# A change to a kernel

A Trainium2 kernel in raw Bass. Each change is traced through the code before it is run; then its result is given, and at the end why.

## The inputs

The reference program's inputs, by name, type and shape:

~~~text
L0_attn_x: float32 [4, 1024, 256]
L0_attn_norm_scale: float32 [256]
L0_attn_w_in: float32 [256, 1024]
L0_attn_conv_w: float32 [4, 1, 512]
L0_attn_conv_b: float32 [512]
L0_attn_A_log: float32 [512, 16]
L0_attn_D: float32 [512]
L0_attn_w_xproj: float32 [512, 48]
L0_attn_w_dt: float32 [16, 512]
L0_attn_b_dt: float32 [512]
L0_attn_w_out: float32 [512, 256]
L0_ffn_norm_weight: float32 [256]
L0_ffn_router_w: float32 [8, 256]
L0_ffn_sw1: float32 [256, 1024]
L0_ffn_sb1: float32 [1024]
L0_ffn_sw2: float32 [1024, 256]
L0_ffn_sb2: float32 [256]
L0_ffn_ew1: float32 [8, 256, 1024]
L0_ffn_eb1: float32 [8, 1024]
L0_ffn_ew2: float32 [8, 1024, 256]
L0_ffn_eb2: float32 [8, 256]
~~~

## The kernel

This version passes the check below. Parts that the changes do not touch are left out, as marked.

~~~python
from contextlib import ExitStack
import concourse.bass as bass
from concourse import mybir
ALU = mybir.AluOpType
ACT = mybir.ActivationFunctionType
F32 = mybir.dt.float32
I32 = mybir.dt.int32
U32 = mybir.dt.uint32
AX_X = mybir.AxisListType.X
ds = bass.ds
P = 128
TC = 512
NSUB = TC // P
class Chain:
    def __init__(self, eng, sem):
        self.eng, self.sem, self.before, self.n = eng, sem, 0, 0
    def start(self, before):
        self.before, self.n = before, 0
# ... lines 19 to 24 left out
def build(nc, x, norm_scale, w_in, conv_w, conv_b, A_log, D_skip, w_xproj, w_dt, b_dt, w_out,
          norm_weight, router_w, sw1, sb1, sw2, sb2, ew1, eb1, ew2, eb2, out):
    NB, L, D = x.shape
    T = NB * L
    NT = T // TC
    HALVES = L // TC
    NSUBS = T // P
    DI = w_in.shape[1] // 2
    CH = DI // P
    N = A_log.shape[1]
    R = w_dt.shape[0]
    K = conv_w.shape[0]
    DC = D // P
    E, H = eb1.shape
    HC = H // P
    O = ew2.shape[2]
    TOPK = 2
    MC = 2 * CH
# ... lines 43 to 66 left out
    with ExitStack() as whole:
        def sem(name):
            return whole.enter_context(nc.semaphore(name))
        def alloc(ctx):
            return lambda name, shape, dt=F32: ctx.enter_context(nc.sbuf_tensor(name, shape, dt))
        sb = alloc(whole)
        xall = sb("xall", [P, NSUBS, D])
        ident = sb("ident", [P, P])
# ... lines 75 to 85 left out
        psP = whole.enter_context(nc.psum_tensor("psP", [P, 2, TC], F32))
        def vec(name, i=0):
            a = vec_at[name] + i
            return vecs[:, a:a + 1]
# ... lines 90 to 100 left out
        xr = sb("xr", [P, NSUB, D])
        xnT = sb("xnT", [P, DC, TC])
        xraw = sb("xraw", [P, 2, CH, TC + K - 1])
        xs = sb("xs", [P, CH, TC])
        res = sb("res", [P, 2, CH, TC])
        delta = sb("delta", [P, 2, CH, TC])
        u = sb("u", [P, 2, CH, TC])
        spe = sb("spe", [P, CH, TC])
        spr = sb("spr", [P, CH, TC])
        proj = sb("proj", [R + 2 * N, TC])
        NX = 3
        X = sb("X", [P, NX, CH, TC])
# ... lines 113 to 171 left out
        gat = sb("gat", [P, 2, NSUB, TOPK, D])
# ... lines 173 to 175 left out
        fin = sb("fin", [P, 2, NSUB, D])
# ... lines 177 to 182 left out
        s_setup = sem("s_setup")
        s_ssq = sem("s_ssq")
        xr_ready = sem("xr_ready")
        p_full = sem("p_full")
        p_free = [sem(f"p_free{i}") for i in range(2)]
# ... lines 188 to 193 stand in the diff
        sp_link = sem("sp_link")
        delta_ready = sem("delta_ready")
        u_ready = sem("u_ready")
        bx_ready = sem("bx_ready")
        dA_ready = sem("dA_ready")
# ... lines 199 to 241 left out
        slots4_ready = sem("slots4_ready")
        gathered = [sem(f"gathered{i}") for i in range(2)]
        v4_ready = sem("v4_ready")
        sq4_ready = sem("sq4_ready")
        f_link = sem("f_link")
# ... lines 247 to 267 stand in the diff
            if not isinstance(count, int) or count > 0:
                eng.wait_ge(sem, count)
        def stage1_over(eng):
            for i in range(2):
                eng.wait_ge(p_free[i], NT * USES // 2)
        def stage3_over(eng):
            for i in range(2):
                eng.wait_ge(eo_out[i], 16 * (NBLK // 2))
# ... lines 276 to 278 left out
        SETUP = 3 + K * CH + CH + 1
        UBC = [len(range(i, N, NBC)) for i in range(NBC)]
        @block.gpsimd
        def _(pool):
            nc.gpsimd.memset(ident[:], 0.0).then_inc(s_const, 1)
            nc.gpsimd.memset(tri[:], 1.0).then_inc(s_const, 1)
            nc.gpsimd.memset(ones[:], 1.0).then_inc(s_const, 1)
            pool.wait_ge(s_const, 3)
            nc.gpsimd.affine_select(out=ident[:], in_=ident[:], compare_op=ALU.not_equal, fill=1.0, base=0,
# ... lines 288 to 304 stand in the diff
                pool.wait_ge(bc_here[n % NBC], tile_count(b, half, 16 * UBC[n % NBC], 16 * (n // NBC + 1)))
                after(pool, y_acc, tile_count(b, half, N, n - NX + 1 if n >= NX else 0))
# ... lines 307 to 320 stand in the diff
            nc.gpsimd.memset(base[:, 0, :], 0.0).then_inc(s_c2, 1)
            nc.gpsimd.iota(region[:], pattern=[[REGION, E]], base=0, channel_multiplier=0,
                           allow_small_or_imprecise_dtypes=True).then_inc(s_c2, 1)
            nc.gpsimd.iota(blk_no[:], pattern=[[1, NBLK]], base=0, channel_multiplier=0,
                           allow_small_or_imprecise_dtypes=True).then_inc(s_c2, 1)
            pool.wait_ge(s_c2, 5)
            nc.gpsimd.affine_select(out=lower[:], in_=lower[:], compare_op=ALU.is_gt, fill=0.0, base=0,
                                    pattern=[[1, E], [-1, E]], channel_multiplier=0).then_inc(s_c2, 1)
            def one_pass(k):
                pool.wait_ge(nrm_ready, k + 1)
                pool.wait_ge(slots_ready, k + 1)
                settled(pool)
                for j in range(TOPK):
                    for s in range(NSUB):
                        nc.gpsimd.indirect_dma_start(
                            out=rows_dram, out_offset=bass.IndirectOffsetOnAxis(ap=slots_now[:, j, s:s + 1], axis=0),
                            in_=nrm[:, s, :], in_offset=None).then_inc(scattered, 16)
            one_pass(0)
            with pool.Fori(1, NT) as k:
                one_pass(k)
            def gather(b, half):
                pool.wait_ge(slots4_ready, b * HALVES + (half + 1))
# ... lines 343 to 350 left out
            def one_pass(b):
                for half in range(HALVES):
                    gather(b, half)
            one_pass(0)
            with pool.Fori(1, NB) as b:
                one_pass(b)
        @block.sync
        def _(sp):
            sp.dma_start(xall[:], xt.rearrange("(t p) d -> p t d", p=P)).then_inc(s_x, 16)
            for name, src, n in vec_parts:
                sp.dma_start(vrows[vec_at[name]:vec_at[name] + n, :], src).then_inc(s_w1, 16)
            sp.dma_start(A_s[:], A_log.rearrange("(c p) n -> p c n", p=P)).then_inc(s_w1, 16)
            sp.dma_start(w_in_s[:], w_in.rearrange("(c p) n -> p c n", p=P)).then_inc(s_w1, 16)
            sp.dma_start(w_xp_s[:], w_xproj.rearrange("(c p) n -> p c n", p=P)).then_inc(s_w1, 16)
# ... lines 365 to 385 stand in the diff
            sp.dma_start(sw2_s[:], sw2.rearrange("(c p) n -> p c n", p=P)).then_inc(s_w2, 16)
            sp.dma_start(sb2_s[:], sb2.rearrange("(a n) -> a n", a=1).broadcast_to([P, O])).then_inc(s_w2, 16)
            for e in range(E):
                sp.dma_start(ew1_s[:, e], ew1[e].rearrange("(c p) n -> p c n", p=P)).then_inc(s_w3, 16)
                sp.dma_start(ew2_s[:, e], ew2[e].rearrange("(c p) n -> p c n", p=P)).then_inc(s_w3, 16)
            sp.wait_ge(s_c2, 6)
            for i in range(SPARE):
                sp.dma_start(rows_dram[E * REGION + i * P:E * REGION + (i + 1) * P, :], zero[:]).then_inc(zeroed, 16)
            sp.wait_ge(table_ready, 1)
            with sp.Fori(0, E) as e:
                row = sp.value_load(tail_row[0:1, ds(e, 1)], min_val=0, max_val=(E - 1) * REGION + T)
                sp.dma_start(rows_dram[ds(row, P), :], zero[:]).then_inc(zeroed, 16)
            sp.wait_ge(zeroed, 16 * (SPARE + E))
            sp.wait_ge(scattered, 16 * TOPK * NSUBS)
            sp.dma_start(eb2_s[:], eb2.rearrange("(a e) n -> a e n", a=1).broadcast_to([P, E, O])).then_inc(s_eb2, 16)
            def load_block(i, par):
                row = sp.value_load(block_row[0:1, ds(i, 1)], min_val=0, max_val=ROWS - P)
                sp.dma_start(xb[:, par, :], rows_dram[ds(row, P), :]).then_inc(xb_here[par], 16)
            def store_block(i, par):
                sp.wait_ge(eo_ready, i + 1)
                sp.dma_start(eo_dram[ds(i * P, P), :], eo[:, par, :]).then_inc(eo_out[par], 16)
            for i in range(2):
                load_block(i, i)
            def one_pass(t):
                for par in range(2):
                    sp.wait_ge(T_done, t * 2 + (par + 1))
                    load_block(t * 2 + (par + 2), par)
                    store_block(t * 2 + par, par)
# ... lines 414 to 418 left out
            def one_pass(b):
                for half in range(HALVES):
                    sp.wait_ge(fin_ready, b * HALVES + (half + 1))
                    sp.dma_start(ot.rearrange("(t p) d -> p t d", p=P)[:, ds(b * (HALVES * NSUB) + half * NSUB, NSUB), :],
                                 fin[:, half]).then_inc(out_done[half], 16)
            one_pass(0)
            with sp.Fori(1, NB) as b:
                one_pass(b)
            for half in range(HALVES):
                sp.wait_ge(out_done[half], 16 * NB)
        @block.scalar
        def _(act):
            act.wait_ge(s_x, 16)
            for t in range(NSUBS):
                ins = nc.scalar.activation(spe[:, 0, 0:D], xall[:, t, :], ACT.Square,
                                           accum_out=rstd1[:, t:t + 1]).then_inc(s_ssq, 1)
                act.wait_ge(s_ssq, t + 1)
            act.wait_ge(s_setup, 1)
            nc.scalar.activation(rstd1[:], rstd1[:], ACT.Sqrt).then_inc(s_ssq, 1)
            act.wait_ge(s_w1, W1_DMAS * 16)
            nc.scalar.activation(A_s[:], A_s[:], ACT.Exp).then_inc(s_ssq, 1)
# ... lines 440 to 479 stand in the diff
                v = n * CH + c
# ... lines 481 to 495 stand in the diff
                                 ACT.Copy).then_inc(rwT_ready, 1)
            def one_pass(k):
                act.wait_ge(v_ready, k * 2 + 1)
                nc.scalar.activation(sc[:, 1, :], sc[:, 0, :], ACT.Sqrt).then_inc(sq_ready, 1)
                act.wait_ge(x2_ready, k + 1)
                for s in range(NSUB):
                    nc.scalar.activation(junk[:], xall[:, k * NSUB + s, :], ACT.Square,
                                         accum_out=sc[:, 3, s:s + 1]).then_inc(ss_ready, 1)
                    act.wait_ge(ss_ready, k * NSUB + (s + 1))
                act.wait_ge(v_ready, k * 2 + 2)
                nc.scalar.activation(sc[:, 5, :], sc[:, 4, :], ACT.Sqrt).then_inc(sq_ready, 1)
                for d in range(DC):
                    act.wait_ge(tr_full, k * DC + (d + 1))
                    nc.scalar.activation(nT[:, d, :], psA[:, d, :], ACT.Copy,
                                         scale=vec("norm_weight", d)).then_inc(nT_ready, 1)
                act.wait_ge(logit_full, k + 1)
                nc.scalar.activation(prob[:], psA[:, 0, 0:NSUB * E].rearrange("p (s e) -> p s e", s=NSUB),
                                     ACT.Exp, scale=-1.0).then_inc(prob_ready, 1)
                for m in range(HC):
                    act.wait_ge(h_full, k * HC + (m + 1))
                    after(act, o_done, k * HC + max(m - 1, 0))
                    nc.scalar.activation(hT2[:, m % NH, :], psP[:, m % 2, :], ACT.Relu,
                                         bias=vec("sb1", m)).then_inc(relu_done, 1)
# ... lines 519 to 521 left out
            def scale_rows(i, par):
                act.wait_ge(T_done, i + 1)
                for d in range(DC):
                    ins = nc.scalar.activation(nTb[:, par, d, :], psP[:, 0, d * P:(d + 1) * P], ACT.Copy,
                                               scale=vec("norm_weight", d))
                ins.then_inc(nTb_ready, 1)
            def relu(i, par):
                act.wait_ge(hb_ready, i + 1)
                nc.scalar.activation(hT[:, par], hT[:, par], ACT.Relu).then_inc(hr_ready, 1)
            for i in range(2):
                scale_rows(i, i)
            def one_pass(t):
                for par in range(2):
                    relu(t * 2 + par, par)
                    scale_rows(t * 2 + (par + 2), par)
# ... lines 537 to 541 left out
            def one_pass(b):
                for half in range(HALVES):
                    act.wait_ge(v4_ready, b * HALVES + (half + 1))
                    nc.scalar.activation(scf[:, half, 1, :], scf[:, half, 0, :], ACT.Sqrt).then_inc(sq4_ready, 1)
            one_pass(0)
            with act.Fori(1, NB) as b:
                one_pass(b)
        @block.vector
        def _(dve):
            dve.wait_ge(s_ssq, NSUBS)
            nc.vector.tensor_scalar(rstd1[:], rstd1[:], 1.0 / D, 1e-5, ALU.mult, ALU.add).then_inc(s_setup, 1)
# ... lines 553 to 555 left out
            nc.vector.tensor_scalar(A_s[:], A_s[:], -1.0, None, ALU.mult).then_inc(s_setup, 1)
            dve.wait_ge(s_vecs, 1)
            for i in range(K * CH):
                nc.vector.tensor_scalar(convd[:, i, :], ident[:], vec("conv_w", i), None, ALU.mult).then_inc(s_setup, 1)
            for c in range(CH):
# ... lines 561 to 568 stand in the diff
                ins.then_inc(xr_ready, 1)
# ... lines 570 to 575 stand in the diff
                nc.vector.tensor_tensor_scan(X[:, n % NX, c, :], psA[:, c % 2, :], X[:, n % NX, c, :], start,
                                             ALU.mult, ALU.add).then_inc(scan_done, 1)
            def keep_state(b, half, n):
                dve.wait_ge(scan_done, tile_count(b, half, N * CH, (n + 1) * CH))
                nc.vector.tensor_copy(carry[:, :, n:n + 1], X[:, n % NX, :, TC - 1:TC]).then_inc(carry_done, 1)
            def output_step(b, half, n):
                dve.wait_ge(scan_done, tile_count(b, half, N * CH, (n + 1) * CH))
                if half == 0:
                    dve.wait_ge(carry_done, b * N + (n + 1))
                nc.vector.tensor_tensor(X[:, n % NX], X[:, n % NX],
                                        bc[:, n % NBC, 1:2, :].broadcast_to([P, CH, TC]),
                                        ALU.mult).then_inc(hc_ready, 1)
            def step(b, half, n):
                dve.wait_ge(bx_ready, tile_count(b, half, N, n + 1))
                if half and n == 0:
                    dve.wait_ge(carry_done, b * N + N)
                for c in range(CH):
                    scan(b, half, n, c)
                    if c == 0 and n and half == 0:
                        keep_state(b, half, n - 1)
                    if c == 1 and n:
# ... lines 597 to 626 stand in the diff
            link = Chain(dve, d_link)
            def tile2(k):
                rows = xall[:, ds(k * NSUB, NSUB), :]
                def row(s):
                    return xall[:, k * NSUB + s, :]
# ... lines 632 to 639 left out
                nc.vector.tensor_scalar(sc[:, 0, :], mv[:, :, 1], 1e-5, None, ALU.add).then_inc(v_ready, 1)
                dve.wait_ge(sq_ready, k * 2 + 1)
                link.done(nc.vector.reciprocal(sc[:, 2, :], sc[:, 1, :])).wait()
                for s in range(NSUB):
                    ins = nc.vector.tensor_scalar(row(s), row(s), mv[:, s, 0:1], sc[:, 2, s:s + 1],
                                                  ALU.subtract, ALU.mult)
                ins.then_inc(x2_ready, 1)
                dve.wait_ge(ss_ready, k * NSUB + NSUB)
                nc.vector.tensor_scalar(sc[:, 4, :], sc[:, 3, :], 1.0 / D, 1e-8, ALU.mult, ALU.add).then_inc(v_ready, 1)
# ... lines 649 to 657 left out
                link.done(nc.vector.tensor_scalar(prob[:], prob[:], 1.0, None, ALU.add)).wait()
# ... lines 659 to 663 left out
                link.done(nc.vector.tensor_tensor(cme[:], cme[:], lower[:].unsqueeze(1).broadcast_to([P, NSUB, E, E]),
                                                  ALU.mult)).wait()
                link.done(nc.vector.tensor_tensor(cmp[:], cmp[:], cme[:], ALU.add)).wait()
                link.done(nc.vector.tensor_reduce(rank[:], cmp[:], AX_X, ALU.add)).wait()
# ... lines 668 to 674 left out
                for s in range(NSUB):
                    link.done(nc.vector.tensor_tensor(base[:, s + 1, :], base[:, s, :],
                                                      psA[:, 1, (NSUB + s) * E:(NSUB + s + 1) * E], ALU.add)).wait()
                link.done(nc.vector.tensor_tensor(slot[:], base[:, 0:NSUB, :],
                                                  psA[:, 1, 0:NSUB * E].rearrange("p (s e) -> p s e", s=NSUB),
                                                  ALU.add)).wait()
# ... lines 681 to 686 left out
                link.done(nc.vector.tensor_reduce(picked[:], pick[:], AX_X, ALU.add)).wait()
                nc.vector.tensor_copy(slots_now[:], picked[:, TOPK:]).then_inc(slots_ready, 1)
                link.done(nc.vector.tensor_copy(rows_of[:, :, ds(k * NSUB, NSUB)], picked[:, TOPK:]))
                link.done(nc.vector.tensor_tensor(sc[:, 0, :], picked[:, 0], picked[:, 1], ALU.add)).wait()
                link.done(nc.vector.tensor_scalar(sc[:, 0, :], sc[:, 0, :], 1e-6, None, ALU.add)).wait()
                link.done(nc.vector.reciprocal(sc[:, 0, :], sc[:, 0, :])).wait()
                link.done(nc.vector.tensor_tensor(wts[:, :, ds(k * NSUB, NSUB)], picked[:, 0:TOPK],
                                                  sc[:, 0:1, :].broadcast_to([P, TOPK, NSUB]), ALU.mult)).wait()
                dve.wait_ge(o_done, k * HC + HC)
                nc.vector.tensor_tensor(rows, rows, psY[:, :, 0:O], ALU.add).then_inc(acc_done, 1)
            def one_pass(k):
                link.start(k * LINKS2)
                tile2(k)
                assert link.n == LINKS2, link.n
# ... lines 701 to 705 left out
            link.done(nc.vector.tensor_scalar(nblk[:], count, 1.0 / P, (P - 1) / (2.0 * P), ALU.mult, ALU.add)).wait()
# ... lines 707 to 731 left out
            link.done(nc.vector.tensor_tensor(past, past, shift[:, 2:3, :].broadcast_to(many), ALU.mult)).wait()
            link.done(nc.vector.tensor_reduce(shifts[:], past, AX_X, ALU.add)).wait()
# ... lines 734 to 742 left out
            def add_b1(i, par, e):
                dve.wait_ge(HT_done, i + 1)
                bias = vecs[:, ds(e * HC + vec_at["eb1"], HC)].unsqueeze(2).broadcast_to([P, HC, P])
                nc.vector.tensor_tensor(hT[:, par], psY[:, 0:2, :].rearrange("p a (c t) -> p (a c) t", t=P), bias,
                                        ALU.add).then_inc(hb_ready, 1)
            def add_b2(i, par, turn, e):
                dve.wait_ge(B_done, i + 1)
                after(dve, eo_out[par], turn * 16)
                nc.vector.tensor_tensor(eo[:, par, :], psP[:, 1, 0:O], eb2_s[:, e, :], ALU.add).then_inc(eo_ready, 1)
# ... lines 752 to 758 left out
            def one_pass(t):
                for par in range(2):
                    block3(t * 2 + par, par, t)
# ... lines 762 to 767 left out
            def hand_slots(b, half):
                nc.vector.tensor_copy(slots4[:, half], slots[:, :, ds(b * (HALVES * NSUB) + half * NSUB, NSUB)]).then_inc(
                    slots4_ready, 1)
            def tile4(b, half):
# ... lines 772 to 787 left out
                nc.vector.tensor_scalar(scf[:, half, 0, :], mvf[:, half, :, 1], 1e-5, None, ALU.add).then_inc(v4_ready, 1)
                dve.wait_ge(sq4_ready, b * HALVES + (half + 1))
# ... lines 790 to 796 left out
            for half in range(HALVES):
                hand_slots(0, half)
            def one_pass(b):
                link4.start(b * (HALVES * LINKS4))
                for half in range(HALVES):
                    tile4(b, half)
                    hand_slots(b + 1, half)
                assert link4.n == HALVES * LINKS4, link4.n
            one_pass(0)
            with dve.Fori(1, NB - 1) as b:
                one_pass(b)
            link4.start((NB - 1) * (HALVES * LINKS4))
            for half in range(HALVES):
                tile4(NB - 1, half)
        @block.tensor
        def _(pe):
            pe.wait_ge(s_const, 5)
# ... lines 814 to 842 stand in the diff
                    ins = nc.tensor.matmul(dst, convd[:, j * CH + c, :], xraw[:, half, c, j:j + TC],
# ... lines 844 to 861 stand in the diff
                    nc.tensor.matmul(psY[:, c, :], skipd[:, c, :], xs[:, c, :], start=True, stop=False)
            def add_state(b, half, n):
                pe.wait_ge(hc_ready, tile_count(b, half, N, n + 1))
                for c in range(CH):
                    ins = nc.tensor.matmul(psY[:, c, :], ident[:], X[:, n % NX, c, :],
                                           start=False, stop=(n == N - 1))
                ins.then_inc(y_acc, 1)
# ... lines 869 to 898 stand in the diff
                ins = nc.tensor.transpose(psA[:, 0, d * E:(d + 1) * E], rw[:, d * P:(d + 1) * P], ident[0:E, 0:E])
            ins.then_inc(rwT_full, 1)
            pe.wait_ge(rwT_ready, 1)
            def up(k, m):
                after(pe, relu_done, k * HC + max(m - 1, 0))
                for d in range(DC):
                    ins = nc.tensor.matmul(psP[:, m % 2, :], sw1_s[:, d, m * P:(m + 1) * P], nT[:, d, :],
                                           start=(d == 0), stop=(d == DC - 1))
                ins.then_inc(h_full, 1)
            def down(k, m):
                pe.wait_ge(relu_done, k * HC + (m + 1))
                if m == 0:
                    after(pe, acc_done, k)
                for s in range(NSUB):
                    ins = nc.tensor.matmul(psY[:, s, 0:O], hT2[:, m % NH, s * P:(s + 1) * P], sw2_s[:, m, :],
                                           start=(m == 0), stop=(m == HC - 1))
                ins.then_inc(o_done, 1)
            def positions(k):
# ... lines 917 to 921 left out
            def one_pass(k):
                pe.wait_ge(nrm_ready, k + 1)
                after(pe, slots_ready, k)
                for d in range(DC):
                    for s in range(NSUB):
                        ins = nc.tensor.transpose(psA[:, d, s * P:(s + 1) * P], nrm[:, s, d * P:(d + 1) * P], ident[:])
                    ins.then_inc(tr_full, 1)
                pe.wait_ge(nT_ready, k * DC + DC)
                for s in range(NSUB):
                    for d in range(DC):
                        ins = nc.tensor.matmul(psA[:, 0, s * E:(s + 1) * E], nT[:, d, s * P:(s + 1) * P], rwT[:, d, :],
                                               start=(d == 0), stop=(d == DC - 1))
                ins.then_inc(logit_full, 1)
                for m in range(HC):
                    up(k, m)
                    if m == HC // 2:
                        positions(k)
                    if m:
                        down(k, m - 1)
                down(k, HC - 1)
# ... lines 942 to 979 left out
            def one_pass(t):
                for par in range(2):
                    i = t * 2 + par
                    hidden_T(i, par)
                    expert_up(i + 1, 1 - par)
                    expert_down(i, par)
                    rows_T(i + 2, par, t + 1)
# ... lines 987 to 1012 left out
~~~

## The check

Each version is built for the chip and then run in the instruction-level simulator with its race detector on. The run must end, and the outputs must be finite and agree with the reference within bounds. A version can fail by a data race, a semaphore race, a deadlock, NaN or inf, wrong values, a read of memory that it has not written, or a refusal by the build. The simulator fills memory that was never written with NaN and refuses most reads of bytes that still belong to an earlier tile. The race detector takes semaphore waits and drains, with what follows from them, as order. Queue order serves between TensorE's matmuls and transposes, except in the row-tile case below; on another engine it does not order a compute instruction's write after an earlier compute instruction's read, whatever the distance. It also counts as data races, when nothing orders them, two engines on one PSUM bank and 32-partition quadrant, reads included; two matmuls from different row tiles of one tiling mode into one bank and quadrant; and two Pool instructions in which different Q7 cores both read or both write the same 16 partitions, the cores being counted from each operand's start partition. A wait on an engine's compute instruction covers its earlier compute instructions. Most reads of SBUF or PSUM bytes last written under another tensor's name are refused, padding included.

## Change 1, to the kernel above

~~~diff
--- before.py
+++ after.py
@@ -188,6 +188,9 @@
         xraw_ready = sem("xraw_ready")
         bcw_done = sem("bcw_done")
         bc_here = [sem(f"bc_here{i}") for i in range(NBC)]
+        xs_ready = sem("xs_ready")
+        res_ready = sem("res_ready")
+        r_ready = sem("r_ready")
         e_ready = sem("e_ready")
         l_ready = sem("l_ready")
         t1_ready = sem("t1_ready")
@@ -247,21 +250,31 @@
         fin_ready = sem("fin_ready")
         out_done = [sem(f"out_done{i}") for i in range(2)]
         block = whole.enter_context(nc.Block())
-        P_T, P_I, P_C, P_X, P_D, P_O = 0, DC, DC + MC, DC + MC + CH, DC + MC + CH + 1, DC + MC + 2 * CH + 1
-        USES = P_O + 2
+        ORDER = ([("T", d) for d in range(DC)] + [("I", m) for m in range(CH)] + [("C", c) for c in range(CH)]
+                 + [("I", CH), ("X", 0)] + [("D", c) for c in range(CH)]
+                 + [("I", m) for m in range(CH + 1, MC)] + [("O", 0), ("O", 1)])
+        USES = len(ORDER)
         assert USES % 2 == 1
-        def bank_of(half, pos):
-            return (half * USES + pos) % 2
-        def uses_before(b, half, pos):
-            return b * USES + (half * USES + pos) // 2
+        def place(half, use):
+            return (half + (use[0] == "O")) * USES + ORDER.index(use)
+        def skipped(b, half, use):
+            return 0 if isinstance(b, int) and b == 0 and half == 0 and use[0] != "O" else 1
+        def bank_of(half, use):
+            return place(half, use) % 2
+        def uses_before(b, half, use):
+            return b * USES + (place(half, use) // 2 - skipped(b, half, use))
         def tile_count(b, half, per, add=0):
             return b * (2 * per) + (half * per + add)
-        def pwait(eng, b, half, pos):
-            eng.wait_ge(p_full, tile_count(b, half, USES, pos + 1))
-            return psP[:, bank_of(half, pos), :]
-        def evacuated(eng, b, half, *positions):
-            for pos in positions:
-                eng.wait_ge(p_free[bank_of(half, pos)], uses_before(b, half, pos) + 1)
+        def pwait(eng, b, half, use):
+            eng.wait_ge(p_full, b * (2 * USES) + (place(half, use) + 1 - 2 * skipped(b, half, use)))
+            return psP[:, bank_of(half, use), :]
+        def evacuated(eng, b, half, *uses):
+            for use in uses:
+                eng.wait_ge(p_free[bank_of(half, use)], uses_before(b, half, use) + 1)
+        def following(b, half):
+            return (b, 1) if half == 0 else (b + 1, 0)
+        def previous(b, half):
+            return (b, 0) if half == 1 else (b - 1, 1)
         def settled(eng):
             eng.sem_inc(s_passed, 1)
         def after(eng, sem, count):
@@ -288,17 +301,17 @@
                                     pattern=[[-1, P]], channel_multiplier=1).then_inc(s_const, 1)
             nc.gpsimd.affine_select(out=tri[:], in_=tri[:], compare_op=ALU.is_gt, fill=0.0, base=0,
                                     pattern=[[1, P]], channel_multiplier=-1).then_inc(s_const, 1)
-            def softplus_sum(b, half):
-                dl, uu = delta[:, half], u[:, half]
+            def correct(b, half):
                 pool.wait_ge(t1_ready, tile_count(b, half, 1, 1))
                 pool.wait_ge(l_ready, tile_count(b, half, 1, 1))
-                nc.gpsimd.tensor_tensor(spe[:], spe[:], dl, ALU.subtract).then_inc(sp_link, 1)
-                nc.gpsimd.tensor_tensor(spr[:], spr[:], uu, ALU.add).then_inc(sp_link, 1)
-                pool.wait_ge(sp_link, tile_count(b, half, 2, 2))
-                nc.gpsimd.tensor_tensor(dl, spr[:], spe[:], ALU.add).then_inc(delta_ready, 1)
+                nc.gpsimd.tensor_tensor(spe[:], spe[:], delta[:, half], ALU.subtract).then_inc(sp_link, 1)
+            def softplus_sum(b, half):
+                pool.wait_ge(sp_link, tile_count(b, half, 1, 1))
+                pool.wait_ge(r_ready, tile_count(b, half, 1, 1))
+                nc.gpsimd.tensor_tensor(delta[:, half], spr[:], spe[:], ALU.add).then_inc(delta_ready, 1)
+            def input_scale(b, half):
                 pool.wait_ge(delta_ready, tile_count(b, half, 1, 1))
-                evacuated(pool, b, half, P_C + CH - 2, P_C + CH - 1)
-                nc.gpsimd.tensor_tensor(uu, dl, xs[:], ALU.mult).then_inc(u_ready, 1)
+                nc.gpsimd.tensor_tensor(u[:, half], delta[:, half], xs[:], ALU.mult).then_inc(u_ready, 1)
             def input_step(b, half, n):
                 if n == 0:
                     pool.wait_ge(u_ready, tile_count(b, half, 1, 1))
@@ -307,14 +320,21 @@
                 nc.gpsimd.tensor_tensor(X[:, n % NX], u[:, half],
                                         bc[:, n % NBC, 0:1, :].broadcast_to([P, CH, TC]),
                                         ALU.mult).then_inc(bx_ready, 1)
-            def one_pass(b):
+            def period(b, half, first=False, last=False):
+                for n in range(N):
+                    input_step(b, half, n)
+                if not last:
+                    for stage in (correct, softplus_sum, input_scale):
+                        stage(*following(b, half))
+            for stage in (correct, softplus_sum, input_scale):
+                stage(0, 0)
+            period(0, 0, first=True)
+            period(0, 1)
+            with pool.Fori(1, NB - 1) as b:
                 for half in range(HALVES):
-                    softplus_sum(b, half)
-                    for n in range(N):
-                        input_step(b, half, n)
-            one_pass(0)
-            with pool.Fori(1, NB) as b:
-                one_pass(b)
+                    period(b, half)
+            period(NB - 1, 0)
+            period(NB - 1, 1, last=True)
             stage1_over(pool)
             nc.gpsimd.memset(lower[:], 1.0).then_inc(s_c2, 1)
             nc.gpsimd.memset(zero[:], 0.0).then_inc(s_c2, 1)
@@ -365,21 +385,26 @@
             sp.dma_start(w_dt_s[:], w_dt).then_inc(s_w1, 16)
             sp.dma_start(w_out_s[:], w_out.rearrange("(c p) n -> p c n", p=P)).then_inc(s_w1, 16)
             def store_bc(b, half):
-                evacuated(sp, b, half, P_X)
+                evacuated(sp, b, half, ("X", 0))
                 sp.dma_start(bc_dram[half], proj[R:R + 2 * N, :]).then_inc(bcw_done, 16)
-                sp.wait_ge(bcw_done, tile_count(b, half, 16, 16))
             def load_bc(b, half, n):
                 after(sp, hc_ready, tile_count(b, half, N, n - NBC + 1 if n >= NBC else 0))
                 src = bc_dram[half].rearrange("(w n) t -> n w t", w=2)[n:n + 1]
                 sp.dma_start(bc[:, n % NBC], src.broadcast_to([P, 2, TC])).then_inc(bc_here[n % NBC], 16)
-            def one_pass(b):
+            def period(b, half, first=False, last=False):
+                sp.wait_ge(bcw_done, tile_count(b, half, 16, 16))
+                for n in range(N):
+                    load_bc(b, half, n)
+                    if n == 10 and not last:
+                        store_bc(*following(b, half))
+            store_bc(0, 0)
+            period(0, 0, first=True)
+            period(0, 1)
+            with sp.Fori(1, NB - 1) as b:
                 for half in range(HALVES):
-                    store_bc(b, half)
-                    for n in range(N):
-                        load_bc(b, half, n)
-            one_pass(0)
-            with sp.Fori(1, NB) as b:
-                one_pass(b)
+                    period(b, half)
+            period(NB - 1, 0)
+            period(NB - 1, 1, last=True)
             stage1_over(sp)
             sp.dma_start(rw[:], router_w).then_inc(s_w2, 16)
             sp.dma_start(sw1_s[:], sw1.rearrange("(c p) n -> p c n", p=P)).then_inc(s_w2, 16)
@@ -440,40 +465,56 @@
             act.wait_ge(s_vecT, 1)
             nc.scalar.activation(vecs[:], psP[:, 0, 0:NV], ACT.Copy).then_inc(s_vecs, 1)
             act.wait_ge(s_vecs, 1)
-            def prep(b, half):
-                for d in range(DC):
-                    src = pwait(act, b, half, P_T + d)
-                    nc.scalar.activation(xnT[:, d, :], src, ACT.Copy, scale=vec("norm_scale", d)).then_inc(
-                        p_free[bank_of(half, P_T + d)], 1)
-                for m in range(CH):
-                    src = pwait(act, b, half, P_I + m)
-                    nc.scalar.activation(xraw[:, half, m, K - 1:], src, ACT.Copy).then_inc(
-                        p_free[bank_of(half, P_I + m)], 1)
+            def read(b, half, use, out_, func, rows=P, **kw):
+                src = pwait(act, b, half, use)[0:rows, :]
+                nc.scalar.activation(out_, src, func, **kw).then_inc(p_free[bank_of(half, use)], 1)
+            def read_rows(b, half, d):
+                read(b, half, ("T", d), xnT[:, d, :], ACT.Copy, scale=vec("norm_scale", d))
+            def read_in(b, half, m):
+                if m < CH:
+                    read(b, half, ("I", m), xraw[:, half, m, K - 1:], ACT.Copy)
+                else:
+                    read(b, half, ("I", m), res[:, half, m - CH, :], ACT.Copy)
+            def halo(b, half):
                 if half == 1:
-                    evacuated(act, b, 1, P_I + CH - 2, P_I + CH - 1)
+                    evacuated(act, b, 1, ("I", CH - 2), ("I", CH - 1))
                     nc.scalar.activation(xraw[:, 1, :, 0:K - 1], xraw[:, 0, :, TC:TC + K - 1],
                                          ACT.Copy).then_inc(xraw_ready, 1)
-                for m in range(CH):
-                    src = pwait(act, b, half, P_I + CH + m)
-                    nc.scalar.activation(res[:, half, m, :], src, ACT.Silu).then_inc(
-                        p_free[bank_of(half, P_I + CH + m)], 1)
-                after(act, u_ready, tile_count(b, half, 1, 0))
-                for c in range(CH):
-                    src = pwait(act, b, half, P_C + c)
-                    nc.scalar.activation(xs[:, c, :], src, ACT.Silu, bias=vec("conv_b", c)).then_inc(
-                        p_free[bank_of(half, P_C + c)], 1)
-                src = pwait(act, b, half, P_X)
-                nc.scalar.activation(proj[:], src[0:R + 2 * N, :], ACT.Copy).then_inc(
-                    p_free[bank_of(half, P_X)], 1)
-                for c in range(CH):
-                    src = pwait(act, b, half, P_D + c)
-                    nc.scalar.activation(spe[:, c, :], src, ACT.Abs, bias=vec("b_dt", c))
-                    nc.scalar.activation(spr[:, c, :], src, ACT.Relu, bias=vec("b_dt", c)).then_inc(
-                        p_free[bank_of(half, P_D + c)], 1)
-                evacuated(act, b, half, P_D + CH - 2, P_D + CH - 1)
+            def read_conv(b, half, c):
+                if c == 0:
+                    after(act, u_ready, tile_count(b, half, 1, 0))
+                read(b, half, ("C", c), xs[:, c, :], ACT.Identity, bias=vec("conv_b", c))
+            def silu_xs(b, half):
+                evacuated(act, b, half, ("C", CH - 2), ("C", CH - 1))
+                nc.scalar.activation(xs[:], xs[:], ACT.Silu).then_inc(xs_ready, 1)
+            def silu_gate(b, half):
+                evacuated(act, b, half, ("I", MC - 2), ("I", MC - 1))
+                nc.scalar.activation(res[:, half], res[:, half], ACT.Silu).then_inc(res_ready, 1)
+            def read_proj(b, half):
+                read(b, half, ("X", 0), proj[:], ACT.Copy, rows=R + 2 * N)
+            def read_dt(b, half, c):
+                src = pwait(act, b, half, ("D", c))
+                nc.scalar.activation(spe[:, c, :], src, ACT.Abs, bias=vec("b_dt", c))
+                read(b, half, ("D", c), spr[:, c, :], ACT.Relu, bias=vec("b_dt", c))
+            def exp_ln(b, half):
+                evacuated(act, b, half, ("D", CH - 2), ("D", CH - 1))
                 nc.scalar.activation(spe[:], spe[:], ACT.Exp, scale=-1.0).then_inc(e_ready, 1)
                 act.wait_ge(e_ready, tile_count(b, half, 1, 1))
                 nc.scalar.activation(u[:, half], spe[:], ACT.Ln, bias=1.0).then_inc(l_ready, 1)
+            ACT_PARTS = {(1, 1): [(read_rows, 0)], (1, 3): [(read_rows, 1)],
+                         (2, 1): [(read_in, 0)], (2, 3): [(read_in, 1)],
+                         (3, 1): [(read_in, 2)], (3, 3): [(read_in, 3), (halo,)],
+                         (4, 3): [(read_conv, 0)], (5, 3): [(read_conv, 1)], (6, 3): [(read_conv, 2)],
+                         (7, 3): [(read_conv, 3), (silu_xs,)],
+                         (8, 3): [(read_in, 4)],
+                         (9, 3): [(read_proj,)],
+                         (10, 1): [(read_dt, 0)], (10, 3): [(read_dt, 1)],
+                         (11, 1): [(read_dt, 2)], (11, 3): [(read_dt, 3), (exp_ln,)],
+                         (12, 3): [(read_in, 5)], (13, 3): [(read_in, 6)],
+                         (14, 3): [(read_in, 7), (silu_gate,)]}
+            def prep_part(at, b, half):
+                for part, *which in ACT_PARTS.get(at, ()):
+                    part(b, half, *which)
             def decay(b, half, n, c):
                 if n == 0 and c == 0:
                     act.wait_ge(delta_ready, tile_count(b, half, 1, 1))
@@ -481,15 +522,21 @@
                 after(act, scan_done, tile_count(b, half, N * CH, v - 1 if v >= 2 else 0))
                 nc.scalar.activation(psA[:, c % 2, :], delta[:, half, c, :], ACT.Exp,
                                      scale=A_s[:, c, n:n + 1]).then_inc(dA_ready, 1)
-            def one_pass(b):
+            def period(b, half, first=False, last=False):
+                for n in range(N):
+                    for c in range(CH):
+                        decay(b, half, n, c)
+                        if not last:
+                            prep_part((n, c), *following(b, half))
+            for at in sorted(ACT_PARTS):
+                prep_part(at, 0, 0)
+            period(0, 0, first=True)
+            period(0, 1)
+            with act.Fori(1, NB - 1) as b:
                 for half in range(HALVES):
-                    prep(b, half)
-                    for n in range(N):
-                        for c in range(CH):
-                            decay(b, half, n, c)
-            one_pass(0)
-            with act.Fori(1, NB) as b:
-                one_pass(b)
+                    period(b, half)
+            period(NB - 1, 0)
+            period(NB - 1, 1, last=True)
             stage1_over(act)
             act.wait_ge(rwT_full, 1)
             nc.scalar.activation(rwT[:], psA[:, 0, 0:DC * E].rearrange("p (c e) -> p c e", c=DC),
@@ -561,8 +608,10 @@
                 nc.vector.tensor_scalar(skipd[:, c, :], ident[:], vec("D", c), None, ALU.mult).then_inc(s_setup, 1)
             nc.vector.memset(xraw[:, 0, :, 0:K - 1], 0.0).then_inc(s_setup, 1)
             dve.wait_ge(s_setup, SETUP)
-            def norm_rows(b, half, k):
-                after(dve, p_full, tile_count(b, half, USES, 0))
+            def norm_rows(b, half, before=None):
+                k = b * HALVES + half
+                if before:
+                    pwait(dve, *before, ("T", DC - 1))
                 for s in range(NSUB):
                     ins = nc.vector.tensor_scalar(xr[:, s, :], xall[:, k * NSUB + s, :],
                                                   rstd1[:, ds(k * NSUB + s, 1)], None, ALU.mult)
@@ -570,6 +619,9 @@
             def one_plus_e(b, half):
                 dve.wait_ge(e_ready, tile_count(b, half, 1, 1))
                 nc.vector.tensor_scalar(delta[:, half], spe[:], 1.0, -1.0, ALU.add, ALU.add).then_inc(t1_ready, 1)
+            def relu_plus_ln(b, half):
+                dve.wait_ge(l_ready, tile_count(b, half, 1, 1))
+                nc.vector.tensor_tensor(spr[:], spr[:], u[:, half], ALU.add).then_inc(r_ready, 1)
             def scan(b, half, n, c):
                 dve.wait_ge(dA_ready, tile_count(b, half, N * CH, n * CH + c + 1))
                 start = carry[:, c, n:n + 1] if half else 0.0
@@ -597,30 +649,42 @@
                         output_step(b, half, n - 1)
             def gate(b, half):
                 dve.wait_ge(y_acc, tile_count(b, half, N, N))
-                evacuated(dve, b, half, P_I + MC - 2, P_I + MC - 1)
+                dve.wait_ge(res_ready, tile_count(b, half, 1, 1))
                 nc.vector.tensor_tensor(res[:, half], psY[:], res[:, half], ALU.mult).then_inc(z_done, 1)
-            def residual(b, half, k):
+            def residual(b, half):
+                k = b * HALVES + half
                 for j in range(2):
-                    src = pwait(dve, b, half, P_O + j).rearrange("p (s d) -> p s d", s=2)
+                    src = pwait(dve, b, half, ("O", j)).rearrange("p (s d) -> p s d", s=2)
                     rows = xall[:, ds(k * NSUB + 2 * j, 2), :]
                     nc.vector.scalar_tensor_tensor(out=rows, in0=rows, scalar=2.0, in1=src,
                                                    op0=ALU.mult, op1=ALU.add).then_inc(
-                        p_free[bank_of(half, P_O + j)], 1)
-            def one_pass(b):
+                        p_free[bank_of(half, ("O", j))], 1)
+            def period(b, half, first=False, last=False):
+                if not last:
+                    norm_rows(*following(b, half), before=(b, half))
+                for n in range(N):
+                    step(b, half, n)
+                    if n == 0 and not first:
+                        residual(*previous(b, half))
+                    if n == 12 and not last:
+                        one_plus_e(*following(b, half))
+                    if n == 13 and not last:
+                        relu_plus_ln(*following(b, half))
+                if half == 0:
+                    keep_state(b, half, N - 1)
+                output_step(b, half, N - 1)
+                gate(b, half)
+            norm_rows(0, 0)
+            one_plus_e(0, 0)
+            relu_plus_ln(0, 0)
+            period(0, 0, first=True)
+            period(0, 1)
+            with dve.Fori(1, NB - 1) as b:
                 for half in range(HALVES):
-                    k = b * HALVES + half
-                    norm_rows(b, half, k)
-                    one_plus_e(b, half)
-                    for n in range(N):
-                        step(b, half, n)
-                    if half == 0:
-                        keep_state(b, half, N - 1)
-                    output_step(b, half, N - 1)
-                    gate(b, half)
-                    residual(b, half, k)
-            one_pass(0)
-            with dve.Fori(1, NB) as b:
-                one_pass(b)
+                    period(b, half)
+            period(NB - 1, 0)
+            period(NB - 1, 1, last=True)
+            residual(NB - 1, 1)
             stage1_over(dve)
             dve.wait_ge(s_c2, 6)
             dve.wait_ge(s_w2, 4 * 16)
@@ -814,29 +878,28 @@
             pe.wait_ge(s_w1, W1_DMAS * 16)
             nc.tensor.transpose(psP[0:P, 0, 0:NV], vrows[0:NV, :], ident[0:NV, 0:NV]).then_inc(s_vecT, 1)
             pe.wait_ge(s_setup, SETUP)
-            def fill(b, half, pos):
-                i = bank_of(half, pos)
-                after(pe, p_free[i], uses_before(b, half, pos))
+            def fill(b, half, use):
+                i = bank_of(half, use)
+                after(pe, p_free[i], uses_before(b, half, use))
                 return psP[:, i, :]
-            def transposes(b, half):
+            def transposes(b, half, d):
                 pe.wait_ge(xr_ready, tile_count(b, half, 1, 1))
-                for d in range(DC):
-                    dst = fill(b, half, P_T + d)
-                    for s in range(NSUB):
-                        ins = nc.tensor.transpose(dst[:, s * P:(s + 1) * P], xr[:, s, d * P:(d + 1) * P], ident[:])
-                    ins.then_inc(p_full, 1)
+                dst = fill(b, half, ("T", d))
+                for s in range(NSUB):
+                    ins = nc.tensor.transpose(dst[:, s * P:(s + 1) * P], xr[:, s, d * P:(d + 1) * P], ident[:])
+                ins.then_inc(p_full, 1)
             def in_proj(b, half, m):
-                dst = fill(b, half, P_I + m)
+                dst = fill(b, half, ("I", m))
                 if m == 0:
-                    evacuated(pe, b, half, P_T, P_T + 1)
+                    evacuated(pe, b, half, ("T", 0), ("T", 1))
                 for d in range(DC):
                     ins = nc.tensor.matmul(dst, w_in_s[:, d, m * P:(m + 1) * P], xnT[:, d, :],
                                            start=(d == 0), stop=(d == DC - 1))
                 ins.then_inc(p_full, 1)
             def conv(b, half, c):
-                dst = fill(b, half, P_C + c)
+                dst = fill(b, half, ("C", c))
                 if c == 0:
-                    evacuated(pe, b, half, P_I + CH - 2, P_I + CH - 1)
+                    evacuated(pe, b, half, ("I", CH - 2), ("I", CH - 1))
                 if half == 1 and c == 0:
                     pe.wait_ge(xraw_ready, b + 1)
                 for j in range(K):
@@ -844,18 +907,26 @@
                                            start=(j == 0), stop=(j == K - 1))
                 ins.then_inc(p_full, 1)
             def x_proj(b, half):
-                dst = fill(b, half, P_X)
-                evacuated(pe, b, half, P_C + CH - 2, P_C + CH - 1)
+                dst = fill(b, half, ("X", 0))
+                pe.wait_ge(xs_ready, tile_count(b, half, 1, 1))
                 for c in range(CH):
                     ins = nc.tensor.matmul(dst[0:R + 2 * N, :], w_xp_s[:, c, :], xs[:, c, :],
                                            start=(c == 0), stop=(c == CH - 1))
                 ins.then_inc(p_full, 1)
             def dt_proj(b, half, c):
-                dst = fill(b, half, P_D + c)
+                dst = fill(b, half, ("D", c))
                 if c == 0:
-                    evacuated(pe, b, half, P_X)
+                    evacuated(pe, b, half, ("X", 0))
                 nc.tensor.matmul(dst, w_dt_s[:, c * P:(c + 1) * P], proj[0:R, :],
                                  start=True, stop=True).then_inc(p_full, 1)
+            PE_PARTS = {0: [(transposes, 0), (transposes, 1)], 1: [(in_proj, 0), (in_proj, 1)],
+                        2: [(in_proj, 2), (in_proj, 3)], 3: [(conv, 0)], 4: [(conv, 1)], 5: [(conv, 2)],
+                        6: [(conv, 3)], 7: [(in_proj, 4)], 8: [(x_proj,)], 9: [(dt_proj, 0), (dt_proj, 1)],
+                        10: [(dt_proj, 2), (dt_proj, 3)], 11: [(in_proj, 5)], 12: [(in_proj, 6)],
+                        13: [(in_proj, 7)]}
+            def prep_part(n, b, half):
+                for part, *which in PE_PARTS.get(n, ()):
+                    part(b, half, *which)
             def skip(b, half):
                 after(pe, z_done, tile_count(b, half, 1, 0))
                 for c in range(CH):
@@ -869,30 +940,31 @@
             def out_proj(b, half):
                 pe.wait_ge(z_done, tile_count(b, half, 1, 1))
                 for j in range(2):
-                    dst = fill(b, half, P_O + j)
+                    dst = fill(b, half, ("O", j))
                     for i in range(2):
                         s = 2 * j + i
                         for c in range(CH):
                             ins = nc.tensor.matmul(dst[:, i * D:(i + 1) * D], res[:, half, c, s * P:(s + 1) * P],
                                                    w_out_s[:, c, :], start=(c == 0), stop=(c == CH - 1))
                     ins.then_inc(p_full, 1)
-            def one_pass(b):
+            def period(b, half, first=False, last=False):
+                skip(b, half)
+                if not first:
+                    out_proj(*previous(b, half))
+                for n in range(N):
+                    if not last:
+                        prep_part(n, *following(b, half))
+                    add_state(b, half, n)
+            for n in sorted(PE_PARTS):
+                prep_part(n, 0, 0)
+            period(0, 0, first=True)
+            period(0, 1)
+            with pe.Fori(1, NB - 1) as b:
                 for half in range(HALVES):
-                    transposes(b, half)
-                    for m in range(MC):
-                        in_proj(b, half, m)
-                    for c in range(CH):
-                        conv(b, half, c)
-                    x_proj(b, half)
-                    for c in range(CH):
-                        dt_proj(b, half, c)
-                    skip(b, half)
-                    for n in range(N):
-                        add_state(b, half, n)
-                    out_proj(b, half)
-            one_pass(0)
-            with pe.Fori(1, NB) as b:
-                one_pass(b)
+                    period(b, half)
+            period(NB - 1, 0)
+            period(NB - 1, 1, last=True)
+            out_proj(NB - 1, 1)
             stage1_over(pe)
             pe.wait_ge(s_w2, 4 * 16)
             for d in range(DC):
~~~

### Trace

1. Hunks in order.
 - Semaphores: new xs_ready, res_ready, r_ready.
 - Bookkeeping: ORDER replaces P_T..P_O; place, skipped, bank_of, uses_before, pwait and evacuated are rewritten; following and previous are added (psP, p_full, p_free).
 - Pool: softplus split into correct, softplus_sum and input_scale (spe, spr, delta, u, xs), run one tile ahead.
 - SP: store_bc for the next tile after load 10 (proj, bc_dram, bcw_done).
 - ACT: preparation cut into ACT_PARTS between decays (xnT, xraw, res, xs, proj, spe, spr, u).
 - DVE: norm_rows early, relu_plus_ln new, residual one period late (xr, xall).
 - PE: PE_PARTS between add_state calls; skip and out_proj at the period start.

2. Bank arithmetic. `rearrange("p (s d) -> p s d", s=2)` over 512 columns gives D=256, so DC=2; four psY slices and the part tables give CH=4, MC=8. ORDER has 2+4+4+2+4+3+2 = 21 entries, USES is 21, odd. PE really issues prep(0,0) as uses 0..18, prep(0,1) 19..37, O(0,0) 38..39, prep(1,0) 40..58, O(0,1) 59..60, prep(1,1) from 61. The formula: (0,1) T0 gives place 21 less 2 = 19; O0(0,0) gives 21+19-2 = 38; (1,0) T0 gives 42-2 = 40; O0(0,1) gives 42+19-2 = 59. All match. Subtracting 2 keeps parity, and place//2 - 1 is the earlier use count of that bank. A loop variable starts at 1, so `isinstance(b, int)` choosing 1 is right; `previous(b, 0)` with b-1 = 0 is asked only for O, also 1. Final per-bank frees are NT*21/2, as stage1_over asks.

3. Does each consumer follow ORDER? PE parts: T0 T1, I0 I1, I2 I3, C0..C3, I4, X, D0 D1, D2 D3, I5, I6, I7. ACT parts in sorted key order give the same. DVE frees only O. Two engines increment p_free, yet each fill waits for all earlier frees of its bank, so their increments cannot be swapped.

4. Could the interleaving lock up? At a period start PE runs skip (z_done of the last tile) and out_proj; T0 then needs O0 freed by residual, which DVE runs after step 0. From the other engines step 0 needs only bx and dA for n=0, and ACT has no part at n=0. No cycle.
 - Part 1 needs T1 free at ACT (1,3); decay(1,3) needs only scans through (1,1), and X slots 0..2 need no current add_state.
 - Part 3 needs ACT (3,3); bx(3) needs y_acc 1, already behind.
 - Part 8 needs silu_xs at (7,3). Part 9 needs proj at (9,3), which needs X from part 8. bx(9) needs y_acc 7, add_state(6), earlier.
 - Part 10 needs D0 and D1 freed at (10,1) and (10,3), filled in part 9. Part 13 needs I5 freed at (12,3), filled in part 11. ACT (14,3) needs part 13, which needs only add_state(12).
 - DVE waits for e_ready after step 12; exp_ln sits at (11,3). Pool's correct comes after input_step 15, which needs y_acc 13. SP stores after load 10 and waits for ACT (9,3), needing only loads up to 9. The last period omits next-tile work on every engine.

5. Is xs overwritten early? ACT writes xs for the next tile at (4,3) while skip for this tile reads xs. PE issues skip before T0, and ACT has waited for T0's p_full, which covers it. Pool's reader is closed by `after(act, u_ready, ...)`. In-place silu_xs waits for C2 and C3 frees, covering C0 and C1. Pool's input_scale waits only for delta_ready, but Pool waited for l_ready earlier, an ACT instruction after silu_xs.

6. spe, spr, u, delta. correct writes spe after t1_ready (DVE read) and l_ready (Ln read). relu_plus_ln waits for l_ready, which covers the ACT Relu write of spr, and signals r_ready; softplus_sum waits for it and for its own sp_link, one increment per tile. u is overwritten by input_scale only after r_ready. ACT reuses spe and spr at (10,1) after u_ready of the current tile. Writing the other half of delta at n=12 follows bx_ready and dA_ready waits covering its old readers. The sum stays relu + ln + (e - t).

7. res, xnT, xraw. res of the other half is rewritten at (8,3); its reader out_proj(previous) is before T0 on PE, which ACT has waited for. gate waits for res_ready, raised after silu_gate. xnT is last read by I7, whose p_full ACT waited for at (14,3). The halo for (b,1) reads half 0 at (3,3) of period (b,0), before (b+1,0) overwrites it; later ACT waits cover that read. conv for half 1 waits for xraw_ready b+1.

8. proj and bc_dram. Rewriting proj at (9,3) must follow the store of the current tile: SP waits for bcw_done at the period start, then loads, and bc_here, bx_ready, scan_done carry that to ACT. dt_proj's read is covered by D3's p_full. bc_dram of the other half was read by the previous period's loads; SP's hc_ready wait implies their bc_here waits passed. Only one store is in flight, so bcw_done is unambiguous.

9. xr and xall. norm_rows(next) waits through `pwait(dve, *before, ("T", DC - 1))`, so the old xr has been read. residual writes rows that norm_rows of the same tile read on DVE; queue order would not serve, but residual waits for p_full of O, behind PE's xr_ready wait for that tile. Final residual(NB-1,1) follows out_proj(NB-1,1).

10. PSUM and legality. ACT and DVE read psP, Pool touches only SBUF, and psY stays open through transposes and matmuls in other banks; the Trainium skill (PSUM page) says first_mm clears only its own bank and quadrants, so the sum survives. DVE's add has both inputs at partition 0. Identity with a per-partition bias is an ordinary ACTIVATE.

11. Weighing: no fault found. The riskiest access is the xs overwrite at (4,3) against skip, closed by the T0 p_full wait behind skip. Lines left out, such as another user of the old P_ names, are unknown. The forecast is a pass.

Verdict before the run: it passes the check (chance of passing: 87 in 100).

### Result

The version deadlocked.

~~~text
DeadlockException: Deadlock detected!
simulate(): machine quiescent with 42 timeline(s) still parked — deadlock:
  core 0 I-1012: parked on SemWait { wait: SyncWait { sync_type: semaphore, id: 109, ant_name: Some("p_free0"), wait_mode: sem_ge_imm, wait_value: Some(84), wait_reg: None }, receive_overhead_ns: 0 }
  core 0 I-2820: parked on SemWait { wait: SyncWait { sync_type: semaphore, id: 109, ant_name: Some("p_free0"), wait_mode: sem_ge_imm, wait_value: Some(84), wait_reg: None }, receive_overhead_ns: 4 }
  core 0 I-4892: parked on SemWait { wait: SyncWait { sync_type: semaphore, id: 108, ant_name: Some("p_full"), wait_mode: sem_ge_imm, wait_value: Some(186), wait_reg: None }, receive_overhead_ns: 7 }
  core 0 I-523: parked on SemWait { wait: SyncWait { sync_type: semaphore, id: 109, ant_name: Some("p_free0"), wait_mode: sem_ge_imm, wait_value: Some(84), wait_reg: None }, receive_overhead_ns: 8 }
  core 0 I-7019: parked on SemWait { wait: SyncWait { sync_type: semaphore, id: 110, ant_name: Some("p_free1"), wait_mode: sem_ge_imm, wait_value: Some(92), wait_reg: None }, receive_overhead_ns: 29 }
[cut]
~~~

## Trying a fix

The printed lines, before the cut, show three waits for `p_free0` 84, the first wait of `stage1_over` (likely NT = 8, NB = 4), one for `p_full` 186 and one for `p_free1` 92. The last two are `residual(NB - 1, 1)` and `out_proj(NB - 1, 1)`. For O0 of tile (3, 1), `place` gives 2*21 + 19 = 61, so `pwait` asks 126 + 61 + 1 - 2 = 186 and `fill` asks 63 + 30 - 1 = 92. The term `(use[0] == "O")` counts the next tile's 19 preparation uses first, but the last tile has none. Its two uses are numbers 166 and 167. A repair must take 19 off their place, giving fills of 83 and `p_full` 167 and 168. As 19 is odd, the banks change too, so `bank_of` needs `b` at every caller.

~~~diff
--- before.py
+++ after.py
@@ -256,20 +256,21 @@
         USES = len(ORDER)
         assert USES % 2 == 1
-        def place(half, use):
-            return (half + (use[0] == "O")) * USES + ORDER.index(use)
+        def place(b, half, use):
+            final = isinstance(b, int) and b == NB - 1 and half == 1 and use[0] == "O"
+            return (half + (use[0] == "O")) * USES + ORDER.index(use) - (USES - 2 if final else 0)
         def skipped(b, half, use):
             return 0 if isinstance(b, int) and b == 0 and half == 0 and use[0] != "O" else 1
-        def bank_of(half, use):
-            return place(half, use) % 2
+        def bank_of(b, half, use):
+            return place(b, half, use) % 2
         def uses_before(b, half, use):
-            return b * USES + (place(half, use) // 2 - skipped(b, half, use))
+            return b * USES + (place(b, half, use) // 2 - skipped(b, half, use))
         def tile_count(b, half, per, add=0):
             return b * (2 * per) + (half * per + add)
         def pwait(eng, b, half, use):
-            eng.wait_ge(p_full, b * (2 * USES) + (place(half, use) + 1 - 2 * skipped(b, half, use)))
-            return psP[:, bank_of(half, use), :]
+            eng.wait_ge(p_full, b * (2 * USES) + (place(b, half, use) + 1 - 2 * skipped(b, half, use)))
+            return psP[:, bank_of(b, half, use), :]
         def evacuated(eng, b, half, *uses):
             for use in uses:
-                eng.wait_ge(p_free[bank_of(half, use)], uses_before(b, half, use) + 1)
+                eng.wait_ge(p_free[bank_of(b, half, use)], uses_before(b, half, use) + 1)
         def following(b, half):
             return (b, 1) if half == 0 else (b + 1, 0)
@@ -468,5 +469,5 @@
             def read(b, half, use, out_, func, rows=P, **kw):
                 src = pwait(act, b, half, use)[0:rows, :]
-                nc.scalar.activation(out_, src, func, **kw).then_inc(p_free[bank_of(half, use)], 1)
+                nc.scalar.activation(out_, src, func, **kw).then_inc(p_free[bank_of(b, half, use)], 1)
             def read_rows(b, half, d):
                 read(b, half, ("T", d), xnT[:, d, :], ACT.Copy, scale=vec("norm_scale", d))
@@ -659,5 +660,5 @@
                     nc.vector.scalar_tensor_tensor(out=rows, in0=rows, scalar=2.0, in1=src,
                                                    op0=ALU.mult, op1=ALU.add).then_inc(
-                        p_free[bank_of(half, ("O", j))], 1)
+                        p_free[bank_of(b, half, ("O", j))], 1)
             def period(b, half, first=False, last=False):
                 if not last:
@@ -880,5 +881,5 @@
             pe.wait_ge(s_setup, SETUP)
             def fill(b, half, use):
-                i = bank_of(half, use)
+                i = bank_of(b, half, use)
                 after(pe, p_free[i], uses_before(b, half, use))
                 return psP[:, i, :]
~~~

The last O uses get places 42 and 43: banks 0 and 1, fills after 83 frees each, `p_full` 167 and 168, and both banks end at 84, which `stage1_over` asks. Loop variables and every earlier tile keep their old places. The risks are a left-out caller of `bank_of` and a race or wrong value that the deadlock hid; the orders of xs, res, proj and spe recount as closed, so a pass is likely. Chance of passing: 84 in 100.

The patched version passed the check.

The run confirms the recount: the pipeline drains and `stage1_over` is reached. The patched version was not run on a chip. The patch cures the fault, gives up no overlap and adds no wait.

"A repair must take 19 off their place" is too strong. Both banks have had 83 frees by then, so keeping the banks and mending only the `fill`, `evacuated` and `pwait` counts would also fit. That `bank_of` has no left-out caller was a guess, and the run met none.

## Why change 1 failed

A `wait_ge` can pass only if its count is at most the total of increments that can come before it. Before the change each tile ran its own preparation and then its own `out_proj`, so `half * USES + pos` was the true issue number on every trip, the last included. The skewed order holds only while a next tile exists.

The code issues only 84 frees per bank, so 92 is unreachable on a chip as well; it would hang there (not run).

The trace in hindsight. Step 2 went wrong. It checked T0 of `(0,1)` and `(1,0)` and O0 of `(0,0)` and `(0,1)`, then wrote "All match" and "Final per-bank frees are NT*21/2". That total presumes that the last output projection runs, and its place was never computed.

Step 4 had the needed fact, "The last period omits next-tile work on every engine", but used it only to look for cycles. Step 9 likewise took "Final residual(NB-1,1) follows out_proj(NB-1,1)" as an order without evaluating its waits.

The printed lines sufficed. For `out_proj(NB - 1, 1)`, `uses_before` is (NB−1)·21 + 29, that is 21·NB + 8, while all the frees of a bank come to 21·NB, as `stage1_over` shows. The wait for O0 is 8 above even that total, whatever NB is. Step 11 ranked an `xs` overwrite as the main risk and so inherited the gap. The counts that step 2 did compute are right.

To carry over. When a software-pipelined rewrite derives semaphore counts and banks from one position formula, evaluate it for every trip where interleaved work is missing, the drained last one included, and compare each wait with the increments that can come before it.
